# A change to a kernel

A Trainium2 kernel in Tile. Each change is traced through the code before it is run; then its result is given, and at the end why.

## The kernel

This version passes the check below. Parts that the changes do not touch are left out, as marked.

~~~python
from contextlib import ExitStack, nullcontext
from functools import partial
from itertools import chain
import concourse.bass as bass
import concourse.tile as tile
from concourse import mybir, bass_isa
from concourse.masks import make_identity
from concourse._compat import with_exitstack
F32 = mybir.dt.float32
F32R = mybir.dt.float32r
BF16 = mybir.dt.bfloat16
F8 = mybir.dt.float8e4
# ... lines 13 to 16 left out
PSUM = bass.MemoryType.PSUM
P = 128
D = 512
KD = D // P
# ... lines 21 to 27 left out
def kernel_body(
# ... lines 29 to 32 left out
    l1_w_self, l1_b_self, l1_w_nb, l1_b_nb, l1_w_comb, l1_b_comb,
# ... lines 34 to 36 left out
):
    nc = tc.nc
    N = x.shape[0]
    NT = -(-N // P)
    FULL = N // P
    H, HO = l2_w.shape[0], l2_w.shape[2]
# ... lines 43 to 45 left out
    def rows(t):
        return min(P, N - t * P)
    def bcast(vec, n):
        return bass.AP(tensor=vec.tensor, offset=vec.offset, ap=[[0, P], [1, n]])
    const = ctx.enter_context(tc.tile_pool(name="const", bufs=1))
    big = ctx.enter_context(tc.tile_pool(name="big", bufs=1))
    dram = ctx.enter_context(tc.tile_pool(name="dram", bufs=1, space=bass.MemoryType.DRAM))
# ... lines 53 to 64 left out
    rkeep = const.tile([P, NT], F32, name="rkeep")
# ... lines 66 to 68 left out
    r0_dram = dram.tile([N, D], F32, name="r0_dram")
    x1_dram = dram.tile([N, D], F32, name="x1_dram")
    z1_dram = dram.tile([N, D], F32, name="z1_dram")
    x2_dram = dram.tile([N, D], F32, name="x2_dram")
    x3_dram = dram.tile([N, D], F32, name="x3_dram")
    x1_words = dram.tile([N, 2 * D], U16, name="x1_words")
    x2_words = dram.tile([N, 2 * D], U16, name="x2_words")
    o_dram = dram.tile([N, D], F32, name="o_dram")
    oT_dram, rc_dram = [], []
    few = N - (NT - 1) * P
    LAST, TWIN = NT - 1, 32
# ... lines 80 to 84 left out
    def pe(ins):
        for i in ins.ins if isinstance(ins.ins, tuple) else (ins.ins,):
            if behind:
                tc.add_manual_dep(i, behind[0], mybir.DependencyInfo(
                    mybir.DependencyClass.NoSync, mybir.DependencyReason.DATA), reason="order")
            behind[:] = [i.name]
    def as_it_comes(ins):
        return ins
    def layer_norm(pool, y, n, dst, on_scalar=False):
        st = pool.tile([P, 6], F32, name="ln_st")
        nc.vector.bn_stats(st[:n], y)
        mv = pool.tile([P, 2], F32, name="ln_mv")
        nc.vector.bn_aggr(mv[:n], st[:n])
# ... lines 98 to 104 left out
        nc.scalar.activation(dst, y, AF.Identity, bias=mv[:n, 0:1], scale=rs[:n])
    copied = []
    def transposed(pool, psum, src, n, name, order=as_it_comes):
        ps = psum.tile([P, KD, P], F32, name="ps_tr")
        for k in range(KD):
            order(nc.tensor.transpose(ps[:, k, :n], src[:, k * P:(k + 1) * P], ident[:n, :n]))
        dst = pool.tile([P, KD, P], F32, name=name)
        copied[:] = [nc.scalar.copy(dst[:, :, :n], ps[:, :, :n])]
        return dst
    def store_words(room, dst, t, u):
        if t == LAST:
# ... lines 116 to 120 left out
        got = ahead.tile([P, D], F32, name="rows", bufs=3).bitcast(U16).rearrange("p (k n) -> p k n", n=P)
        nc.sync.dma_start_transpose(got, src[t * P:t * P + P, :])
        return got
    def joined(words):
        dst = ahead.tile([P, KD, P], F32, name="xT")
        nc.scalar.copy(dst.rearrange("p k n -> p (k n)").bitcast(U16).rearrange("p (x h) -> p x h", h=2),
                       words.rearrange("p (h k) n -> p (k n) h", h=2))
        return dst
    def from_words(words, src, psum):
        got = early(2, NT, lambda t: turned_words(words, t) if t < LAST else fetched(src, t, few))
        return early(0, NT, lambda t: joined(got(t)) if t < LAST else transposed(ahead, psum, got(t), few, "xT"))
    def transpose_weight(room, psum, dst, src, queues=(nc.sync,)):
        for ki in range(KD):
            queues[ki % len(queues)].dma_start(room[ki], src[ki * P:(ki + 1) * P, :])
        for ki in range(KD):
            ps = psum.tile([P, KD, P], F32, name="ps_tr")
            for ko in range(KD):
                pe(nc.tensor.transpose(ps[:, ko, :], room[ki][:, ko * P:(ko + 1) * P], ident))
            yield nc.vector.tensor_copy(dst[:, :, ki * P:(ki + 1) * P], ps)
    fast = ctx.enter_context(ExitStack())
    ahead = fast.enter_context(tc.tile_pool(name="ahead", bufs=2))
    def weight_tile():
        return ahead.tile([P, KD, 2, D // 2 + H], F32, name="w", bufs=1)
    def weight():
        return weight_tile().rearrange("p k a c -> p (k a c)")[:, :KD * D].rearrange("p (k c) -> p k c", k=KD)
    def early(first, n, make):
        made = {}
        def get(i, **how):
            for j in range(len(made), min(i + first + 1, n)):
# ... lines 150 to 152 left out
    def load_weight(dst, src, queue):
        queue.dma_start(dst, src.rearrange("(k p) c -> p k c", p=P))
    def fetched(src, t, n, pool=ahead, name="rows", bufs=None, log=None):
        x_ = pool.tile([P, D], F32, name=name, bufs=bufs or (3 if pool is ahead else None))
        ins = nc.sync.dma_start(x_[:n], src[t * P:t * P + n, :])
        if log is not None:
            log.append(ins)
# ... lines 160 to 172 left out
        return nc.vector.scalar_tensor_tensor(dst, u, 0.01, u, op0=OP.mult, op1=OP.max)
    with ExitStack() as phase:
        yp = phase.enter_context(tc.tile_pool(name="y", bufs=1))
# ... lines 176 to 182 left out
        weight2 = yp.tile([P, KD, D], F32, name="weight2")
# ... lines 184 to 189 left out
        yH, yL = (partial(part_of, i) for i in range(2))
        ps_tr = phase.enter_context(tc.tile_pool(name="ps_tr", bufs=2, space=PSUM))
        ps_mm = phase.enter_context(tc.tile_pool(name="ps_mm", bufs=1, space=PSUM))
        ps_a = phase.enter_context(tc.tile_pool(name="ps_a", bufs=4, space=PSUM))
        sums = lambda dtype=F32, shape=(P, D): ps_a.tile(list(shape), dtype, name="acc", tag="acc")
        sm = phase.enter_context(tc.tile_pool(name="l01", bufs=2))
# ... lines 196 to 200 left out
        def keep_y(t, n, pm):
            highs[t] = nc.scalar.copy(yH(t)[:n], pm[:n])
            if t == LAST:
                low = slice(TWIN, TWIN + n)
                nc.scalar.copy(yL(t)[low], pm[low])
                return nc.vector.tensor_sub(yH(t)[low], pm[low], yL(t)[low].bitcast(F32))
            return nc.vector.tensor_sub(yL(t)[:n], pm[:n], yH(t)[:n].bitcast(F32))
        def halves(j):
            return (yH,) if j == LAST else (yH, yL)
        def product(xT, n, w, which, order=as_it_comes, pm=None):
            pm = ps_mm.tile([P, D], F32, name=f"pm{which}") if pm is None else pm
            if n == few and order is as_it_comes:
                nc.gpsimd.memset(xT[:, :, n:32], 0.0)
                for k in range(KD):
                    nc.tensor.matmul(pm[32 * k:32 * k + 32], xT[:, k, :32], w[:, k, :], start=True, stop=True)
                u = sm.tile([P, D], F32, name="u")
                nc.scalar.copy(u, pm)
                pm = sums()
                nc.tensor.matmul(pm[:TWIN + few], groups4[:, :TWIN + few], u, start=True, stop=True)
                return pm
            m = n
            if n == few:
                m = TWIN + n
                nc.gpsimd.memset(xT[:, :, n:TWIN], 0.0)
                nc.gpsimd.tensor_copy(xT[:, :, TWIN:m], xT[:, :, :n])
            for k in range(KD):
                order(nc.tensor.matmul(pm[:m], xT[:, k, :m], w[:, k, :], start=(k == 0), stop=(k == KD - 1)))
# ... lines 228 to 235 stand in the diff
            return m
        def count(i, m, c0=0, c1=N, to=None):
            t, n = turns[i], rows(turns[i])
            nc.scalar.activation(m[:n, c0:c1], m[:n, c0:c1], AF.Sigmoid, bias=gate[:n], scale=STEP,
                                 accum_out=cnts[:n, t:t + 1] if to is None else to[:n])
        def place(i, m, places, part, of):
            n = rows(turns[i])
            c0, c1 = N * part // of, N * (part + 1) // of
            nc.vector.tensor_tensor_scan(places[:n, :c1 - c0], m[:n, c0:c1], over[:n].to_broadcast([n, c1 - c0]),
                                         places[:n, c0 - N * (part - 1) // of - 1:][:, :1] if part else -KEEP - 0.5,
                                         OP.add, OP.min)
            return nc.vector.tensor_mul(m[:n, c0:c1], m[:n, c0:c1], places[:n, :c1 - c0])
        def turn_here(i, m, psum, order=as_it_comes):
            t, n = turns[i], rows(turns[i])
            for g0 in range(0, NT, G):
                g1 = min(g0 + G, NT)
                ps = psum()
                for j in range(g0, g1):
                    w = rows(j)
                    order(nc.tensor.transpose(ps[:w, j - g0, :n], m[:n, j * P:j * P + w], identb[:n, :n]))
                parts = [(P, g0, min(g1, FULL))] + ([(rows(FULL), FULL, NT)] if g1 > FULL else [])
                for w, a, b in parts:
                    if a < b:
                        nc.scalar.activation(maskT[:w, a:b, t * P:t * P + n], ps[:w, a - g0:b - g0, :n], AF.Sign,
                                             saturate=False)
                yield
        def turn(i, m, into):
            nc.sync.dma_start_transpose(into, m)
        def signs(i, into):
            t, n = turns[i], rows(turns[i])
            for w, a, b in [(P, a, min(a + G, FULL)) for a in range(0, FULL, G)] + [(few, FULL, NT)]:
                nc.scalar.activation(maskT[:w, a:b, t * P:t * P + n], into[:w, a:b, :n], AF.Sign, saturate=False)
                yield
        def twins(a, b):
            b = min(b * P, N)
            nc.gpsimd.dma_start(maskT[TWIN:TWIN + few, LAST, a * P:b], maskT[:few, LAST, a * P:b])
        with ExitStack() as ph:
            st = ph.enter_context(tc.tile_pool(name="l0a", bufs=1))
            wnT, wlT = weight(), weight2
            room = [maskT[:, G + k, :4 * D].bitcast(F32) for k in range(2 * KD)]
            fetches = []
            xs = early(2, NT, lambda t: fetched(x, t, rows(t), log=fetches))
            xTs = early(0, NT, lambda t, order=as_it_comes: transposed(ahead, ps_tr, xs(t), rows(t), "xT", order))
            warm = sums()
            for _ in range(8):
                pe(nc.tensor.matmul(warm[:, :P], ones, ones, start=True, stop=True))
            first_weights = list(transpose_weight(room[:KD], ps_tr, wnT, l0_w_nb, (nc.sync, nc.scalar)))
            line_weights = transpose_weight(room[KD:], ps_tr, wlT, l0_w_line)
            lows = {}
            xT = xTs(0, order=pe)
            lows[0] = keep_y(0, P, product(xT, P, wnT, 0, pe))
            xT = xTs(1, order=pe)
            weights_made = [next(line_weights) for _ in range(2)][0]
            pm = product(xT, P, wnT, 0, pe, sums())
            with tc.issue_after(list(line_weights)[-1].ins):
                lows[1] = keep_y(1, P, pm)
            b_line = bias(bcast(l0_b_line, D))
            def mask_tile():
                return st.tile([P, NT * P], BF16, name="m", bufs=3)
            def mask_rows(i):
# ... lines 296 to 302 stand in the diff
            def by_dma(i):
                return i % 2 == 0 and i < HERE - 2
            def turned_tile():
                return end_tile(BF16)[:, :NT * P].rearrange("p (t n) -> p t n", n=P)
            masks = early(1, HERE, mask_rows)
            intos = {}
            def turn_next(i):
                if not by_dma(i):
                    for _ in turn_here(i, masks(i), lambda: sums(BF16, (P, G, P)), pe):
                        pass
                    return
                assert len(intos) < 2
                intos[i] = turned_tile()
                with tc.issue_after(fetches[-1].ins):
                    turn(i, masks(i), intos[i])
                due.append((t + 2, i))
            def signs_of(i, t):
                with tc.issue_after(highs[t].ins):
                    for _ in signs(i, intos.pop(i)):
                        pass
            masks(0)
            nc.gpsimd.memset(maskT[:, NT - 1, :], 0.0)
            nc.gpsimd.memset(maskT[:, :, N:], 0.0)
            counted = turned = 0
            due, stored = [], {}
            for t in range(NT):
                n = rows(t)
                if t == END:
                    assert not due and turned >= HERE - 2
                    ends[:] = [end_tile(F32R) for _ in range(2)]
                    for y in (yH, yL):
                        nc.gpsimd.memset(y(LAST).bitcast(F32), 0.0)
                if t > 1:
                    lows[t] = keep_y(t, n, product(xTs(t, order=pe), n, wnT, 0, pe, sums() if t % 2 else None))
                xT = xTs(t)
                if t + 1 < NT:
                    xTs(t + 1, order=pe)
                while due and due[0][0] <= t:
                    signs_of(due.pop(0)[1], t)
                while turned < min(HERE, counted - (t + 2 < NT and not by_dma(turned))):
                    turn_next(turned)
                    turned += 1
                now = counted < min(HERE, -(-t * HERE // (NT - 4)))
                if now:
                    with tc.issue_after(stored[t - 1].ins) if t > 2 else nullcontext():
                        m = masks(counted)
                    places = st.tile([P, N // 2], BF16, name="places", bufs=1)
                    with tc.issue_after(highs[t].ins), tc.issue_after(copied[0].ins):
                        count(counted, m)
                    with tc.issue_after(lows[t].ins):
                        place(counted, m, places, 0, 2)
                pm = product(xT, n, wlT, 1, pe, None if t % 2 else sums())
                u = sm.tile([P, D], F32, name="u")
                low = nc.vector.tensor_add(u[:n], pm[:n], b_line[:n])
                stored[t] = nc.gpsimd.dma_start(r0_dram[t * P:t * P + n, :], u[:n])
                if now:
                    with tc.issue_after(low.ins):
# ... lines 360 to 367 stand in the diff
            def kept(b, j):
                w = (b[1] - b[0]) * P
                g = 4 * P // w
                kT = st.tile([P, 4 * P], F32R, name="kT", bufs=2).rearrange("p (g n) -> p g n", g=g)
                made = nc.scalar.activation(kT, maskT[:, j:j + g, b[0] * P:b[0] * P + w], AF.Relu, scale=-1.0)
                return [kT[:, i, :] for i in range(g)], made
            def other_masks():
                def room(i):
# ... lines 376 to 393 stand in the diff
                    rest = more[:, i % 2:i % 2 + 1]
                    count(i, m, N // 2, N, rest)
                    nc.vector.tensor_add(cnts[:n, t:t + 1], cnts[:n, t:t + 1], rest[:n])
# ... lines 397 to 415 stand in the diff
            def reciprocals(ts_):
                nc.vector.tensor_scalar(has[:, ts_], cnts[:, ts_], 0.5, None, op0=OP.is_gt)
                one = rkeep[:, ts_]
                nc.vector.tensor_scalar(one, cnts[:, ts_], KEEP, 1.0, op0=OP.min, op1=OP.max)
                nc.vector.reciprocal(one, one)
            def finish(ts_, us):
                r0s = early(1, len(ts_), lambda i: fetched(r0_dram, ts_[i], rows(ts_[i])))
                for i, t in enumerate(ts_):
                    n, u, r0 = rows(t), us[t], r0s(i)
                    nc.vector.tensor_add(u[:n], u[:n], b_nb[:n])
                    leaky(u[:n], u[:n])
                    with tc.issue_after(low.ins):
                        leaky(r0, r0)
                    nc.gpsimd.dma_start(r0, x[t * P:t * P + n, :], accum_op=OP.add)
                    yield
                    nc.vector.scalar_tensor_tensor(u[:n], u[:n], has[:n, t:t + 1], r0, op0=OP.mult, op1=OP.add)
                    layer_norm(sm, u[:n], n, u[:n])
                    nc.gpsimd.dma_start(x1_dram[t * P:t * P + n, :], u[:n])
# ... lines 434 to 476 stand in the diff
                    w_src, w_view, a_srcs, heads = atts[layer]
                    ab, wr = spare[:, s // KD % 2, :], spare[:, 2 + s % 2, :]
                    if k == 0:
                        nc.sync.dma_start(ab.rearrange("p (h o) -> p h o", h=heads), a_srcs[i])
                    nc.sync.dma_start(*w_view(wr, w_src, k))
                    return ab, wr
                nxt = load(0)
                yield
                for s, (layer, i, k) in enumerate(steps):
                    (ab, wr), nxt = nxt, load(s + 1) if s + 1 < len(steps) else None
                    heads = atts[layer][3]
                    nc.vector.tensor_mul(wr, wr, ab)
                    nc.vector.tensor_reduce(wa[:, layer, k, i, :heads],
                                            wr.rearrange("p (h o) -> p h o", h=heads), AX.X, OP.add)
# ... lines 491 to 508 stand in the diff
                            nc.tensor.matmul(pa[t], kT[:, (t - b[0]) * P:(t - b[0] + 1) * P], y(j),
# ... lines 510 to 531 stand in the diff
                            nc.vector.tensor_scalar(maskT[:, p, :], maskT[:, p, :], 0.0, None, op0=OP.not_equal,
# ... lines 533 to 539 stand in the diff
                nc.gpsimd.dma_start(z1_dram[t * P:t * P + n, :], u[:n])
                next(todo, None)
            for _ in both:
                pass
        with ExitStack() as ph:
            st = ph.enter_context(tc.tile_pool(name="l1b", bufs=2))
            for t in range(NT):
                n = rows(t)
                x1 = fetched(x1_dram, t, n, st, "x1")
                z1 = fetched(z1_dram, t, n, st, "z1")
                pa = sums()
                for g0 in range(0, NT, G):
                    g1 = min(g0 + G, NT)
                    mf = st.tile([P, G, P], F32R, name="mf")
                    nc.scalar.copy(mf[:, :g1 - g0, :], maskT[:, g0:g1, t * P:(t + 1) * P])
                    for j in range(g0, g1):
                        for y in halves(j):
                            nc.tensor.matmul(pa, mf[:, j - g0, :], y(j),
                                             start=(j == 0 and y is yH), stop=(j == LAST))
                u = sm.tile([P, D], F32, name="u")
                nc.vector.scalar_tensor_tensor(u[:n], pa[:n], rdeg[:n, t:t + 1], z1, op0=OP.mult, op1=OP.add)
                nc.vector.scalar_tensor_tensor(u[:n], u[:n], 0.0, x1, op0=OP.max, op1=OP.add)
                layer_norm(sm, u[:n], n, u[:n])
                nc.gpsimd.dma_start(x2_dram[t * P:t * P + n, :], u[:n])
                store_words(x1, x2_words, t, u)
# ... lines 565 to 582 left out
    cuts = [-((-NT * i) // nb) for i in range(nb + 1)]
    blocks = list(zip(cuts[:-1], cuts[1:]))
    def last_rows(cuts, skip):
        for g in (2, 3):
            for a, z in cuts:
                c0, c1 = a * P, min(z * P, N)
                nc.sync.dma_start(maskT[g * TWIN:g * TWIN + few, LAST, c0:c1 - skip], maskT[:few, LAST, c0 + skip:c1])
# ... lines 590 to 609 left out
    def project(name, source, layer, v_dram, cuts, turned=None, first=None):
        w_src, w_view, _, heads = atts[layer]
# ... lines 612 to 619 left out
        with ExitStack() as ph:
            sm = ph.enter_context(tc.tile_pool(name=f"{name}_s", bufs=2))
            ps_tr = ph.enter_context(tc.tile_pool(name=f"{name}_ptr", bufs=2, space=PSUM))
            ps_v, ps_mm = (ph.enter_context(tc.tile_pool(name=f"{name}_{k}", bufs=2, space=PSUM))
                           for k in (("pv", "pmm") if first else ("pmm", "pv")))
            if not first:
                ps_v, ps_mm = ps_mm, ps_v
            xs = early(1, NT, lambda t: source(sm, t, rows(t)))
            xTs = (early(0, NT, lambda t: transposed(ahead, ps_tr, xs(t), rows(t), "xT")) if source else
                   from_words(x2_words, x2_dram, ps_tr))
# ... lines 630 to 634 left out
            def keep_v(t):
                n = rows(t)
                vrow = sm.tile([heads, P], F32, name="vrow")
                ps = ps_v.tile([P, P], F32, name="ps_v")
                nc.tensor.transpose(ps[:heads, :n], bs[t][:n, :heads], ident[:n, :n])
                scaled["v"] = nc.scalar.activation(vrow[:, :n], ps[:heads, :n], AF.Exp, scale=ALPHA - 1.0)
                nc.scalar.dma_start(v_dram[:, t * P:t * P + n], vrow[:, :n])
            for t in range(NT):
                n = rows(t)
                xT = xTs(t)
                if t + 1 < NT:
                    xTs(t + 1)
                pm = [ps_mm.tile([P, D // 2 + H], F32, name=f"pm{a}") for a in range(2)]
                m = n
                if t == LAST:
                    m = 3 * TWIN + n
                    nc.gpsimd.memset(xT[:, :, n:TWIN], 0.0)
                    nc.gpsimd.tensor_copy(xT[:, :, TWIN:2 * TWIN], xT[:, :, :TWIN])
                    nc.gpsimd.tensor_copy(xT[:, :, 2 * TWIN:m], xT[:, :, :TWIN + n])
                for k in range(KD):
                    for a in range(2):
                        nc.tensor.matmul(pm[a][:m, :D // 2 + heads], xT[:, k, :m], w[:, k, a, :D // 2 + heads],
# ... lines 657 to 660 left out
                nc.vector.tensor_copy(d, pm[1][:n, D // 2:D // 2 + heads])
                b = bs[t] = sm.tile([P, H], F32, name="b")
                nc.vector.tensor_scalar(b[:n, :heads], pm[0][:n, D // 2:D // 2 + heads], -RANGE, RANGE,
                                        op0=OP.max, op1=OP.min)
                d2 = d if m == n else pm[1][:m, D // 2:D // 2 + heads]
                nc.scalar.activation(ecol[:m, t, :heads], d2, AF.Exp, scale=ALPHA)
                nc.scalar.activation(ucol[:m, t, :heads], d2, AF.Exp, scale=1.0 - ALPHA)
                with tc.issue_after(scaled[t - 1].ins) if first and t else nullcontext():
                    made = first(t) if first else None
                for a in range(2):
                    to, src = R2[:m, t, a * D // 2:(a + 1) * D // 2], pm[a][:m, :D // 2]
                    if heads > 1:
                        with tc.issue_after(made.ins) if made else nullcontext():
# ... lines 674 to 676 left out
                    else:
                        scaled[t] = nc.scalar.activation(to, src, AF.Copy, scale=ecol[:m, t, 0:1])
                if heads > 1:
                    nc.scalar.activation(vcol[:n, t, :], b[:n, :], AF.Exp, scale=ALPHA - 1.0)
                    for g in (1, 3) if t == LAST else ():
                        at = slice(g * TWIN, g * TWIN + n)
# ... lines 683 to 685 left out
                a, z = next(c for c in cuts if c[0] <= t < c[1])
                if t == z - 1:
                    if heads > 1:
# ... lines 689 to 695 left out
                        if z == NT:
                            at_last = pairs_c[:, LAST]
# ... lines 698 to 702 left out
                            for a_, z_ in ((TWIN, 2 * TWIN), (2 * TWIN, P)):
                                nc.gpsimd.memset(parts_m[a_:z_, LAST], 0.0)
# ... lines 705 to 711 left out
    class Weights:
# ... lines 713 to 723 left out
        def weights(self, b, h, j, v, skip=0, e=None):
            c0, w = self.blocks[b][0] * P, self.width(b) - skip
            if e is None:
# ... lines 727 to 738 left out
        def first(self, t):
# ... lines 740 to 745 left out
            self.early.append(self.weights(0, i % 2, i // 2, self.vs[i % 2]))
            return self.made
        def above(self, b, h, j, e, skip=0):
            w = self.width(b) - skip
            c = self.pool.tile([P, self.W], F8, name="c", bufs=11)
            nc.scalar.activation(c[:, :w], e[:, :w], AF.Sigmoid, bias=bcol[:, j, h:h + 1], scale=STEP, saturate=False)
            return c
    for i, (a, z) in enumerate(blocks):
        oT_dram.append(dram.tile([D, (z - a) * P], F32, name=f"oT_dram{i}"))
        rc_dram.append(dram.tile([H, 12 * P], F32, name=f"rc_dram{i}"))
    def heads_attention(name, att, as_rows, exps, meanwhile={}):
        with ExitStack() as ph:
            ps_o = ph.enter_context(tc.tile_pool(name=f"{name}_po", bufs=4, space=PSUM))
            ps_d = ph.enter_context(tc.tile_pool(name=f"{name}_pd", bufs=1, space=PSUM))
            ps_t = ph.enter_context(tc.tile_pool(name=f"{name}_pt", bufs=1, space=PSUM))
            ps_s = ph.enter_context(tc.tile_pool(name=f"{name}_ps", bufs=1, space=PSUM))
            sm = ph.enter_context(tc.tile_pool(name=f"{name}_sm", bufs=2))
# ... lines 763 to 770 left out
            def copied(p):
                dT = sm.tile([P, Q], F32, name="dT")
                nc.scalar.copy(dT, p[:, :Q])
                return dT
            sums = ps_s.tile([P, 512], F32, name="sums")
            of_c = sums[:, :24 * H].rearrange("p (t g q h) -> p t g q h", t=3, g=4, q=2)
            of_m = sums[:, 24 * H:48 * H].rearrange("p (b t g h) -> p b t g h", b=2, t=3, g=4)
# ... lines 778 to 793 left out
            def divisors(b, p, pair):
                for i, j, hs, cs in pair:
                    if j == LAST:
# ... lines 797 to 802 left out
                    for h, c in zip(hs, cs):
# ... lines 804 to 806 left out
            def finish(b, h0, p, pair, oT, last):
                t0, t1 = att.blocks[b]
                nt = t1 - t0
                feats, w = slice(h0 * HO, (h0 + 2) * HO), att.width(b)
# ... lines 811 to 825 left out
                def turn(a0):
                    ps = got[a0] = ps_t.tile([P, 512], F32, name="ps_t").rearrange("p (t c) -> p t c", c=P)
                    for t in range(a0, min(a0 + 4, nt)):
                        n = rows(t0 + t)
                        pe(nc.tensor.transpose(ps[:n, t - a0, :], oT[:, a0 // 4, (t - a0) * P:(t - a0) * P + n], ident))
                def store(a0):
                    a1, full, ps = min(a0 + 4, nt), min(t1, FULL) - t0, got[a0]
                    o = (att.pool.tile([P, att.W], F32, name="e", bufs=5)[:, :KD * P].rearrange("p (t c) -> p t c", t=KD)
                         if last else ahead.tile([P, KD, P], F32, name="xT"))
                    for n, a, z in [(P, a0, min(a1, full)), (rows(NT - 1), max(a0, full), a1)]:
                        if a >= z:
                            continue
                        nc.scalar.copy(o[:n, a - a0:z - a0], ps[:n, a - a0:z - a0])
# ... lines 839 to 844 left out
                def spread():
                    ps = ps_t.tile([P, 512], F32, name="ps_t")
                    pe(nc.tensor.transpose(ps[:12 * H, :P], rcs[:, b].rearrange("p h t -> p (h t)"), ident))
                    r = late.tile([P, D], F32, name="spare", bufs=2)[:12 * H, :P]
                    nc.scalar.copy(r, ps[:12 * H, :P])
# ... lines 850 to 863 left out
            order = [*range(10), LAST, *range(10, LAST)]
            for r, (b, h0) in enumerate(runs):
# ... lines 866 to 869 left out
                po = [ps_o.tile([P, 512], F32, name="po", tag="po") for _ in parts]
# ... lines 871 to 874 left out
                for i_, j in enumerate(order):
                    if j == LAST:
# ... lines 877 to 880 left out
                    else:
                        es = [att.weights(b, h, j, v) if r or 2 * i_ + k >= att.many else att.early[2 * i_ + k]
                              for k, (h, v) in enumerate(zip(hs, vs))]
                        with tc.issue_after(exps.ins) if r == 0 and i_ < 2 else nullcontext():
                            cs = [att.above(b, h, j, e) for h, e in zip(hs, es)]
                    for i, (c0, c1) in enumerate(parts):
                        for k, (h, e) in enumerate(zip(hs, es)):
                            at, a = slice(0, P), c0
                            if j == LAST:
                                s_ = int(c0 >= SEG)
                                at, a = slice(TWIN * (2 * s_ + k), TWIN * (2 * s_ + k + 1)), c0 - SEG * s_
# ... lines 892 to 896 left out
                    pair.append((i_, j, hs, cs))
# ... lines 898 to 900 left out
                for i, (c0, c1) in enumerate(parts):
                    nc.scalar.copy(oT[:, i, :c1 - c0], po[i][:, :c1 - c0])
# ... lines 903 to 913 left out
    def elu(pool, dst, src, n, w):
        e = pool.tile([P, D], F32, name="spare", bufs=2)
        nc.vector.tensor_scalar(e[:n, :w], src, 0.0, None, op0=OP.min)
        nc.scalar.activation(e[:n, :w], e[:n, :w], AF.Exp)
        nc.vector.tensor_scalar(dst, src, 0.0, None, op0=OP.max)
        nc.vector.scalar_tensor_tensor(dst, e[:n, :w], -1.0, dst, op0=OP.add, op1=OP.add)
    def summed(sm, t, n):
        o = fetched(o_dram, t, n) if t < 2 else fetched(o_dram, t, n, sm, "o", 3)
        x2 = fetched(x2_dram, t, n, late, "spare", 2)
        b = next(i for i, (a, z) in enumerate(blocks) if a <= t < z)
# ... lines 924 to 926 left out
        x3 = o if t < 2 else ahead.tile([P, D], F32, name="rows", bufs=3)[:n]
# ... lines 928 to 931 left out
    def elu_turned(sm, t0, t1):
        if t0 < 3:
            o = ahead.tile([P, D], F32, name="rows", bufs=3).rearrange("p (k n) -> p k n", k=KD)
            rc = (ahead.tile([P, KD, P], F32, name="xT") if t0 < 2 else
                  late.tile([P, D], F32, name="spare", bufs=2).rearrange("p (k n) -> p k n", k=KD))
# ... lines 937 to 939 left out
        for b, (a, z) in enumerate(blocks):
            c0, c1 = max(a, t0), min(z, t1)
            if c0 < c1:
                w = sum(rows(t) for t in range(c0, c1))
                to, cols = slice((c0 - t0) * P, (c0 - t0) * P + w), slice((c0 - a) * P, (c0 - a) * P + w)
                with tc.issue_after(loads[-1].ins) if loads else nullcontext():
                    loads.append(nc.sync.dma_start(
                        o[:, :, to], oT_dram[b].rearrange("(k p) n -> p k n", p=P)[:, :, cols]))
                for q in range(2):
                    with tc.issue_after(loads[-1].ins):
                        loads.append(nc.sync.dma_start(
# ... lines 951 to 958 left out
    class Last:
        def __init__(self, ph, tag, flat, pool=None):
            self.ps_l = ph.enter_context(tc.tile_pool(name=f"{tag}ps_l4", bufs=3 if pool else 2, space=PSUM))
            self.sm = sm = ph.enter_context(tc.tile_pool(name=f"{tag}sm4", bufs=2))
            self.pool = pool
            ends = (0, KD * FF, KD * FF + KF * D, KD * FF + KF * D + KD * 512)
            self.lin1, self.lin2, self.hT = (flat[:, a:b].rearrange("p (k f) -> p k f", k=k)
                                             for a, b, k in zip(ends[:-1], ends[1:], (KD, KF, KD)))
            self.b1 = sm.tile([P, KF], F32, name="b1", bufs=1)
            self.b2 = sm.tile([P, D], F32, name="b2", bufs=1)
        def load(self, behind=None):
            with tc.issue_after(behind.ins) if behind else nullcontext():
# ... lines 971 to 975 left out
        def finish(self, sums, den, w, t0, t1):
# ... lines 977 to 979 left out
            for k in range(KD):
                nc.vector.tensor_mul(hT[:, k, :w], sums[k], rc[:, :w])
                elu(sm, hT[:, k, :w], hT[:, k, :w], P, w)
                if k % 2:
                    yield
            for c0 in range(t0, t1, 2):
                yield from self.mlp(c0, min(c0 + 2, t1), hT[:, :, (c0 - t0) * P:])
        def mlp(self, t0, t1, h):
            sm = self.sm
            w = sum(rows(t) for t in range(t0, t1))
            if self.pool:
                gT = weight().rearrange("p k (f n) -> p (k f) n", n=2 * P)
# ... lines 992 to 998 left out
            for f in range(KF):
# ... lines 1000 to 1004 left out
                if f % 2:
                    yield
            def end(t, n, pl):
                y = (self.pool or sm).tile([P, D], F32, name="xT")
# ... lines 1009 to 1012 left out
            for t in sorted(range(t0, t1), key=rows):
                n = rows(t)
                pl = self.ps_l.tile([P, 512], F32, name="pl")
                if n == few and self.pool:
# ... lines 1017 to 1021 left out
                    held = t, n, self.pool.tile([P, D], F32, name="xT")
                    nc.scalar.copy(held[2], pl)
                    continue
                for f in range(KF):
                    nc.tensor.matmul(pl[:n], gT[:, f, (t - t0) * P:(t - t0) * P + n], self.lin2[:, f, :],
                                     start=(f == 0), stop=(f == KF - 1))
                    if f == KF // 2 - 1:
# ... lines 1029 to 1032 left out
                        yield
                end(t, n, pl)
                yield
    quads = [(t, min(t + 4, NT)) for t in range(0, NT, 4)]
    def last_attention(ph, att, last):
        ps_n = ph.enter_context(tc.tile_pool(name="ps_n4", bufs=1, space=PSUM))
        ps_d = ph.enter_context(tc.tile_pool(name="ps_d4", bufs=1, space=PSUM))
        todo = iter(())
# ... lines 1041 to 1054 left out
        for b, (t0, t1) in enumerate(quads):
# ... lines 1056 to 1064 left out
            for j in range(NT):
                e = ahead_e[:, j] if b == end_b and j < AHEAD else weighed(b, j, v, acc)
                for k in range(KD):
                    at = slice(k * TWIN, k * TWIN + TWIN) if j == LAST else slice(0, P)
# ... lines 1069 to 1075 left out
                if 1 < j and (b + 1 < len(quads) or j < 16):
                    next(todo, None)
# ... lines 1078 to 1080 left out
            sums = [last.hT[:, k, :w] for k in range(KD)]
# ... lines 1082 to 1088 left out
            left, todo = todo, last.finish(sums, den[:, :w], w, t0, t1)
# ... lines 1090 to 1094 left out
        for _ in todo:
# ... lines 1096 to 1109 left out
    with tc.tile_pool(name="okp", bufs=1, space=PSUM) as pp, tc.tile_pool(name="oks", bufs=1) as sp:
# ... lines 1111 to 1119 left out
    def general(ctx):
# ... lines 1121 to 1133 left out
        with tc.tile_pool(name="gmask", bufs=2) as lp, tc.tile_pool(name="gps_tb", bufs=2, space=PSUM) as ps_tb:
            for t in range(NT):
# ... lines 1136 to 1141 left out
                for j in range(NT):
                    w = rows(j)
                    ps = ps_tb.tile([P, P], BF16, name="ps_tb")
# ... lines 1145 to 1151 left out
        def project(name, before, w_src, w_view, a_srcs, heads):
            o = D // heads
            with ExitStack() as ph:
                wp = ph.enter_context(tc.tile_pool(name=f"g{name}_w", bufs=1))
                sm = ph.enter_context(tc.tile_pool(name=f"g{name}_s", bufs=3))
                ps_tr = ph.enter_context(tc.tile_pool(name=f"g{name}_ptr", bufs=2, space=PSUM))
                ps_mm = ph.enter_context(tc.tile_pool(name=f"g{name}_pmm", bufs=2, space=PSUM))
# ... lines 1159 to 1167 left out
                for t in range(NT):
                    n = rows(t)
                    before(sm, t, n)
                    xT = transposed(sm, ps_tr, xa[:n, t, :], n, "xT")
                    pm = ps_mm.tile([P, D], F32, name="pm")
# ... lines 1173 to 1191 left out
        class Attention:
# ... lines 1193 to 1201 left out
            def row_max(self, b, h):
# ... lines 1203 to 1212 left out
                for c0 in range(t0, t1, 4):
                    c1 = min(c0 + 4, t1)
                    ps = self.ps_t.tile([P, 4, P], F32, name="ps_t")
# ... lines 1216 to 1230 left out
            def shifts(self, b):
                t0, t1 = self.blocks[b]
                nt, hs = t1 - t0, self.heads
                ts_ = slice(t0, t1)
# ... lines 1235 to 1252 left out
                for c0 in range(0, nt, 4):
                    c1 = min(c0 + 4, nt)
                    ps = self.ps_t.tile([P, 4, P], F32, name="ps_t")
# ... lines 1256 to 1261 left out
            def load_shifts(self, b, h):
                t0, _ = self.blocks[b]
                w = self.width(b)
                bc = self.pool.tile([P, 2, self.W], F32, name="bc", bufs=1)
# ... lines 1266 to 1268 left out
            def weights(self, b, h, j, bc):
                t0, _ = self.blocks[b]
# ... lines 1271 to 1279 left out
        def heads_attention(name, add):
            with ExitStack() as ph:
                ps_t = ph.enter_context(tc.tile_pool(name=f"g{name}_pt", bufs=2, space=PSUM))
                ps_o = ph.enter_context(tc.tile_pool(name=f"g{name}_po", bufs=2, space=PSUM))
                sm = ph.enter_context(tc.tile_pool(name=f"g{name}_sm", bufs=2))
                nb = 3
                cuts = [(NT * i) // nb for i in range(nb + 1)]
                att = Attention(ph, name, H, list(zip(cuts[:-1], cuts[1:])), ps_t)
                def main(b, h, bc, meanwhile):
# ... lines 1289 to 1304 left out
                    for c0 in range(t0, t1, 4):
                        c1 = min(c0 + 4, t1)
                        ps = ps_t.tile([P, 4, P], F32, name="ps_t")
# ... lines 1308 to 1329 left out
                for b in range(nb):
                    bc = att.load_shifts(b, 0)
                    for h in range(H):
                        nxt = att.load_shifts(b, h + 1) if h + 1 < H else None
                        main(b, h, bc, att.ahead(b + 1, h))
                        bc = nxt
# ... lines 1336 to 1340 left out
        with ExitStack() as ph:
            ps_t = ph.enter_context(tc.tile_pool(name="gps_t4", bufs=1, space=PSUM))
# ... lines 1343 to 1348 left out
            for b, (t0, t1) in enumerate(quads):
                bc, meanwhile, w = att.load_shifts(b, 0), att.ahead(b + 1, 0), att.width(b)
# ... lines 1351 to 1374 left out
def kernel(**inputs):
# ... lines 1376 to 1382 left out
    for name in _INS:
        a = _np.ascontiguousarray(inputs[name])
        arrays[f"in_{name}_dram"] = a
        args.append(nc.dram_tensor(f"in_{name}_dram", a.shape, _mybir.dt.from_np(a.dtype), kind="ExternalInput").ap())
    for i, (shape, dtype) in enumerate(_OUTS):
        dt = _mybir.dt.from_np(_np.dtype(dtype))
        args.append(nc.dram_tensor(f"out_{i}_dram", shape, dt, kind="ExternalOutput").ap())
# ... lines 1390 to 1394 left out
~~~

## The check

Each version is built for the chip and then run in the instruction-level simulator with its race detector on. The run must end, and the outputs must be finite and agree with the reference within bounds. A version can fail by a data race, a semaphore race, a deadlock, NaN or inf, wrong values, a read of memory that it has not written, or a refusal by the build. The simulator fills memory that was never written with NaN and refuses most reads of bytes that still belong to an earlier tile. Tile gives a tile its slot at its first write; tiles of one tag take their slots in the order in which the code first writes them, while other ready work may be reordered; a deadlock over slots is found when the kernel is built.

## Change 1, to the kernel above

~~~diff
--- before.py
+++ after.py
@@ -228,8 +228,7 @@
             return pm
         HERE = NT - 8
         cuts = [(b, min(b + 4, NT)) for b in range(0, NT, 4)]
-        cuts = cuts[-1:] + cuts[:-1]
-        turns = [t for b in cuts for t in range(*b)]
+        turns = range(NT)
         def load_mask(i, m):
             n = rows(turns[i])
             nc.gpsimd.dma_start(m[:n, :N], adj[turns[i] * P:turns[i] * P + n, :], max_dma_last_dim=N * 2)
@@ -296,7 +295,7 @@
                 m = mask_tile()
                 if i < 3:
                     with tc.issue_after(weights_made.ins):
-                        nc.vector.memset(m[:, (0 if rows(turns[i]) < P else N - 1):], 0.0)
+                        nc.vector.memset(m[:, N - 1:], 0.0)
                 else:
                     nc.gpsimd.memset(m[:, N:], 0.0)
                 return load_mask(i, m)
@@ -360,8 +359,7 @@
                         place(counted, m, places, 1, 2)
                     counted += 1
             with tc.issue_after(stored[LAST].ins):
-                twins(0, turns[HERE - 1] + 1)
-                twins(turns[0], NT)
+                twins(0, HERE)
         with ExitStack() as ph:
             st = ph.enter_context(tc.tile_pool(name="l0b", bufs=1))
             b_nb = bias(bcast(l0_b_nb, D), nc.sync)
@@ -376,18 +374,17 @@
                     r = (ahead.tile([P, 2 * KD * (D + 2 * H)], BF16, name="w", tag="w", bufs=1) if i % 2 else
                          st.tile([P, 2 * KD * D], BF16, name="spare", tag="spare"))
                     m = r[:, :NT * P]
-                    nc.gpsimd.memset(m[:, N:], 0.0)
+                    nc.gpsimd.memset(m[:, N if i < LAST else 0:], 0.0)
                     load_mask(i, m)
                     return m, r[:, NT * P:NT * P + N // 4 + 1]
                 got, left = {HERE: room(HERE)}, iter(())
                 into = weight2.rearrange("p k c -> p (k c)").bitcast(BF16)[:, :NT * P].rearrange("p (t n) -> p t n", n=P)
+                for _ in range(5):
+                    yield
                 for i in range(HERE, NT):
                     if i + 1 < NT:
                         got[i + 1] = room(i + 1)
                     m, places = got.pop(i)
-                    if i == HERE:
-                        for _ in range(5):
-                            yield
                     t, n = turns[i], rows(turns[i])
                     count(i, m, 0, N // 2)
                     yield
@@ -397,19 +394,21 @@
                     yield
                     for part in range(4):
                         place(i, m, places, part, 4)
+                        if part == 3:
+                            next(left, None)
+                        yield
+                    for _ in range(3):
                         next(left, None)
                         yield
                     for _ in left:
                         pass
-                    yield
-                    yield
                     turn(i, m, into)
                     left = chain(signs(i, into), map(twins, turns[i:i + 1], [turns[i] + 1]))
                     yield
-                    yield
-                    yield
-                for _ in left:
-                    yield
+                    if i < LAST:
+                        yield
+                        yield
+                signs_left.append(left)
                 nc.vector.tensor_scalar(iso, cnts, 0.5, None, op0=OP.is_lt)
                 nc.vector.tensor_scalar(rdeg, cnts, 1.0, None, op0=OP.max)
                 nc.vector.reciprocal(rdeg, rdeg)
@@ -434,43 +433,50 @@
                     yield
                     store_words(r0 if t % 2 or ts_ == range(*cuts[-1]) else words, x1_words, t, u)
                     yield
-            wnb, wself = [], weight2
+            made1, signs_left = [], []
             acc, words = (sm.tile([P, D], F32, name="u") for _ in range(2))
             bias1 = sm.tile([P, D], F32, name="bias1", bufs=1)
             def weights1():
-                spare = st.tile([P, KD, D], F32, name="spare", tag="spare")
-                first = weight()
-                order = [(w, m) for w in (l1_w_self, l1_w_nb) for m in range(KD)]
+                first, second = st.tile([P, KD, D], F32, name="spare", tag="spare"), weight2
+                bcs = []
+                order = [(w, m) for w in (l1_w_nb, l1_w_self) for m in range(KD)]
+                load_weight(first, l1_w_comb[D:2 * D, :], nc.sync)
                 nxt_rows = fetched(*order.pop(0), P)
                 nc.sync.dma_start(bias1, bcast(l1_b_comb, D))
-                for i, (b_in, wc, dst) in enumerate(((l1_b_self, first, wself),
-                                                     (l1_b_nb, spare, None))):
-                    bc = sm.tile([P, KD], F32, name="bc")
+                for b_in in (l1_b_nb, l1_b_self):
+                    bcs.append(sm.tile([P, KD], F32, name="bc"))
                     with nc.allow_non_contiguous_dma(reason="512 numbers, once"):
-                        nc.sync.dma_start(bc, b_in.rearrange("(k p) -> p k", p=P))
-                    load_weight(wc, l1_w_comb[i * D:(i + 1) * D, :], nc.sync)
-                    if i == 0:
-                        yield
-                    if dst is None:
-                        dst = weight()
-                        wnb.append(dst)
+                        nc.sync.dma_start(bcs[-1], b_in.rearrange("(k p) -> p k", p=P))
+                yield
+                for i, (bc, wc) in enumerate(zip(bcs, (first, second))):
+                    dst = weight() if i == 0 else st.tile([P, KD, D], F32, name="spare", tag="spare")
+                    made1.append(dst)
                     for m in range(KD):
+                        ps = ps_tr.tile([P, KD, P], F32, name="ps_tr").rearrange("p k n -> p (k n)")
                         xT = transposed(ahead, ps_tr, nxt_rows, P, "xT")
                         nxt_rows = fetched(*order.pop(0), P) if order else None
+                        if i == 0:
+                            next(signs_left[0] if m else iter(()), None)
                         yield
-                        nc.scalar.copy(dst[:, m, :], product(xT, P, wc, 1))
+                        nc.scalar.copy(dst[:, m, :], product(xT, P, wc, 1, pm=ps))
                         if i == 0 and m == 0:
                             nc.vector.tensor_scalar(acc, wc[:, 0, :], bc[:, 0:1], None, op0=OP.mult)
                         else:
                             nc.vector.scalar_tensor_tensor(acc, wc[:, m, :], bc[:, m:m + 1], acc,
                                                            op0=OP.mult, op1=OP.add)
+                        if i == 0 and m == KD - 2:
+                            for _ in signs_left[0]:
+                                pass
+                            load_weight(second, l1_w_comb[:D, :], nc.sync)
+                        elif i == 0 and m:
+                            next(signs_left[0], None)
                         yield
-                pm = ps_mm.tile([P, D], F32, name="pm1")
+                pm = ps_tr.tile([P, KD, P], F32, name="ps_tr").rearrange("p k n -> p (k n)")
                 nc.tensor.matmul(pm, ones, acc, start=True, stop=True)
                 nc.vector.tensor_add(bias1, pm, bias1)
                 yield
             def vectors():
-                spare = st.tile([P, KD, D], F32, name="spare", tag="spare")
+                spare = weight2
                 steps = [(layer, i, k) for layer in range(len(atts)) for i in range(2) for k in range(KD)]
                 def load(s):
                     layer, i, k = steps[s]
@@ -491,18 +497,25 @@
                     yield
             todo, both = iter(()), chain(other_masks(), weights1(), vectors())
             nxt, nxt_made = kept(cuts[0], 0)
-            kTs = []
+            kTs, us, copies = [], {}, []
+            banks = [sums, sums, sums, sums] + [partial(ps_mm.tile, [P, D], F32, name=f"pm{i}") for i in range(2)]
+            def copy_of(t, b, pa_t):
+                us[t] = st.tile([P, D], F32, name=f"u{t - b[0]}")
+                nc.scalar.activation(us[t][:rows(t)], pa_t[:rows(t)], AF.Copy, scale=rkeep[:rows(t), t:t + 1])
             for i, b in enumerate(cuts):
                 ts_ = range(*b)
-                pa = {t: sums() for t in ts_}
+                pa = {t: banks[t % 6]() for t in ts_}
                 for j in range(NT):
                     if not kTs:
                         kTs = nxt
-                        after = j + len(kTs)
-                        if after < NT:
-                            nxt, nxt_made = kept(b, after)
+                        following = j + len(kTs)
+                        if following < NT:
+                            nxt, nxt_made = kept(b, following)
                         elif i + 1 < len(cuts):
                             nxt, nxt_made = kept(cuts[i + 1], 0)
+                        with tc.issue_after(nxt_made.ins):
+                            while copies:
+                                copy_of(*copies.pop(0))
                     kT = kTs.pop(0)
                     for t in ts_:
                         for y in halves(j):
@@ -510,22 +523,20 @@
                                              start=(j == 0 and y is yH), stop=(j == LAST))
                     if j % 3:
                         next(todo, None)
-                    if i or j % 2:
+                    if len(ts_) > 2 or j % 2:
                         with tc.issue_after(nxt_made.ins):
                             next(both, None)
-                with tc.issue_after(nxt_made.ins):
-                    reciprocals(slice(*b))
-                us = {}
-                for t in ts_:
-                    n = rows(t)
-                    us[t] = st.tile([P, D], F32, name=f"u{t - b[0]}")
-                    nc.scalar.activation(us[t][:n], pa[t][:n], AF.Copy, scale=rkeep[:n, t:t + 1])
+                    if j == NT // 2:
+                        reciprocals(slice(*b))
+                copies = [(t, b, pa[t]) for t in ts_]
+                for _ in range(2):
+                    copy_of(*copies.pop(0))
                 todo = finish(ts_, us)
             xTs = from_words(x1_words, x1_dram, ps_tr)
             for t in range(NT):
                 n = rows(t)
                 xT = xTs(t)
-                low = keep_y(t, n, product(xT, n, wnb[0], 0, pm=sums()))
+                low = keep_y(t, n, product(xT, n, made1[0], 0, pm=sums()))
                 for p in {19: (16, 17), 20: (18, 19), 21: (20, 21)}.get(t, (t - 3,)):
                     if p >= 0:
                         with tc.issue_after(low.ins):
@@ -533,7 +544,7 @@
                                                     saturate=False)
                 if t + 1 < NT:
                     xTs(t + 1)
-                pm = product(xT, n, wself, 1, pm=sums())
+                pm = product(xT, n, made1[1], 1, pm=sums())
                 u = sm.tile([P, D], F32, name="u")
                 nc.vector.tensor_add(u[:n], pm[:n], bias1[:n])
                 next(both, None)
~~~

### Trace

1. The hunks in order.
- H1: `turns = range(NT)`; `cuts` stays in natural order, so the short tile LAST is the final turn.
- H2: the memset for `i < 3` covers `m[:, N - 1:]` only (tag `m`, 3 slots).
- H3: one call, `twins(0, HERE)`.
- H4: `room` zeroes all of `m` when `i == LAST`; five yields move before the loop.
- H5: yields re-spaced; the last `left` goes into `signs_left` undrained.
- H6: `weights1` uses `first` (tag `spare`), `second` = `weight2`, `dst` = `w` then `spare`; products go to `ps_tr` tiles; `vectors` uses `weight2`.
- H7: `pa` rotates over 4 `acc` slots plus `pm0`, `pm1`; some `copy_of` calls are deferred; `reciprocals` moves to `j == NT // 2`.
- H8: `made1[0]`, `made1[1]` replace `wnb[0]`, `wself`.

2. Sizes. N is not printed. The map `{19: (16, 17), 20: (18, 19), 21: (20, 21)}` finishes tiles up to 21, which gives NT = 22, LAST = 21, HERE = 14. `cuts` is (0,4), (4,8), (8,12), (12,16), (16,20), (20,22).

3. H1 to H4. Turns 0 to 13 are full tiles, so `load_mask` writes all 128 rows of `m[:, :N]` and the memset writes the tail. For i = 21, `room` zeroes the whole of `m` before the short load, so `turn(i, m, into)` reads written rows. `twins(0, 14)` covers columns of tiles 0 to 13. Tiles 14 to 21 get `twins(t, t+1)` from their `left` chain. These hunks are closed.

4. When are tiles 14 to 21 ready? `both` advances once per j in four-tile blocks, 22 steps per block. One turn i of `other_masks` yields 1 + 1 + 4 + 3 + 1 + 2 = 12 times; lines 390 to 393 are left out and may add to that. With the five opening yields, turn 14+k starts on step 6+12k.
- `cnts` of tile 16 is complete at step 31 and tile 19 at step 67. Block 4 calls `reciprocals` after step 88+12 = 100.
- Tile 15 completes at step 19. Block 3 calls at step 78.
- Tile 21 starts at step 90 and is counted at step 91. Block 5 starts after step 110.
- The signs of tile 19 are drained in turn 20, by about step 87. `kept(cuts[4], 0)` is issued near j = 21 of block 3: `w` = 512, `g` = 1, so at j = 21 `following` = 22 and the call comes before step 88. `for _ in left: pass` of turn 20 runs on step 78+9 = 87, at j = 20. The order holds by one step with the printed yields.

5. The last `left`. `turn` for i = 21 runs on step 99 and yields once. Step 100 appends to `signs_left`, writes `iso` and `rdeg`, and enters `weights1` up to its first yield. `signs_left[0]` exists before its use. Each m takes two steps: m = 0 takes 101 and 102, m = 1 takes 103 and 104, m = 2 takes 105 and 106. On step 106 `for _ in signs_left[0]: pass` drains the chain, `twins(21, 22)` included. `kept(cuts[5], 0)` is issued at j = 21 of block 4, before step 110. maskT columns of tile 21 are written by then, so this closes.

6. `weight2`. Its readers through `into` are drained before `load_weight(second, ...)` in program order, so the tracked write-after-read edge orders them. Half i = 1 reads `second` afterwards. `vectors` overwrites it after `weights1` ends. The pairing holds: `first` is `l1_w_comb[D:2*D]` with `l1_w_nb` and `l1_b_nb`, and `made1[0]` replaces `wnb[0]`.

7. Tags `spare` and `w`. Odd i uses `w` and even i uses `spare`, one slot each. `room(i+1)` is written at the start of turn i and, for i > 14, needs the slot of room i-1, whose last reader is `turn(i-1)`, already issued. Room 14 and room 15 are different tags. `first` follows room 20. `dst` = `weight()` follows room 21, whose transpose was issued at step 99. The i = 1 `dst` follows `first`, whose last readers are the product and the `acc` update of m = 3. No slot waits on later work.

8. `made1[1]` timing. Block 4 gives 22 steps, up to 110. Steps 107 and 108 finish m = 3 of i = 0. Step 109 appends `made1[1]`. Block 5 gives 11 steps at odd j, 111 to 121. The i = 1 half ends on step 116, and `bias1` is finished on step 117. All this precedes the layer 1 loop.

9. Tag `ps_tr`, two slots. `ps` is created before `transposed`, but slots come at first write. The transpose tile is written first and released by the scalar copy. `ps` is written by `product` on the next step and released by `nc.scalar.copy(dst...)`. Between the two steps, only `finish`, `kept` and the matmuls run, and the printed `finish` and `kept` lines use no `ps_tr`. With n = P the group starts with `start=(k == 0)` on a whole bank.

10. `banks[t % 6]`. Block 0 takes acc×4. Block 1 (t = 4 to 7) takes pm0, pm1, acc, acc. Block 2 takes acc, acc, pm0, pm1. Block 3 repeats block 0. After block 0, tiles 0 and 1 are copied at once, which frees two acc slots for 6 and 7. After block 1, pm0 and pm1 are copied at once; 6 and 7 are deferred while 8 and 9 take the slots of 2 and 3. After block 2, 8 and 9 are copied; the four acc slots are then free for 12 to 15, since 6 and 7 were copied at j = 0 of block 2. Deferred copies are traced at j = 0, before that block's matmuls. No cycle appears.

11. Deferred copies and `us`. `finish` starts only at j = 1 (`j % 3`), after `copies` is drained at j = 0, where `kTs` is empty. `u{t - b[0]}` has one slot, so the previous `finish` must be done. There are 14 steps per block at `j % 3`. `finish` has about four yields per tile, 16 for four tiles; lines 397 to 415 and part of 434 are not fully shown. The passing code has the same count, with blocks of four followed by blocks of four. The printed yields are one after the accumulate DMA, one after the x1 store and one after `store_words`, three per tile, 12 in all, which fits 14. Block 5 has two tiles, both copied at once.

12. `has` and `rkeep` at mid-block. `reciprocals` writes only slice `b`; the previous block's `finish` and its deferred copies read other columns.

13. Last block's `finish` against `from_words`. `store_words` tests `ts_ == range(*cuts[-1])`. In the passing code `cuts[-1]` was (16,20); now the final block is (20,22). `todo` advances once per t, and tiles 20 and 21 need six steps. `early(2, NT)` fetches tile 20 at about t = 17, long after step 6. `words` remains free for reuse. In `finish`, tile 21 now follows a full tile: `r0s` and `u[:n]` use `rows(t)`.

14. Forecast. No step reached a certain fault. The riskiest access is `kept(cuts[4], 0)` reading maskT columns of tile 19, closed by `for _ in left: pass` on step 87, one step ahead, provided the omitted lines add no yield. The yield tuning of step 4 fits that count exactly. The version is expected to pass.

Verdict before the run: it passes the check (chance of passing: 66 in 100).

### Result

The version passed the check. It also gave the right result on a Trainium2 chip.

## Why change 1 passed

A near version read memory that it had not written, or went out of bounds:

~~~text
RuntimeError: Attempt to read data for sbuf tensor w_2269 (id: 275) accessed memory that's potentially conflicting with
  - w_1890 (line 374, id: 225)
~~~

From that version to this one:

~~~diff
--- before.py
+++ after.py
@@ -375,5 +375,5 @@
                          st.tile([P, 2 * KD * D], BF16, name="spare", tag="spare"))
                     m = r[:, :NT * P]
-                    nc.gpsimd.memset(m[:, N:], 0.0)
+                    nc.gpsimd.memset(m[:, N if i < LAST else 0:], 0.0)
                     load_mask(i, m)
                     return m, r[:, NT * P:NT * P + N // 4 + 1]
~~~

The rule comes from the check and its message, not from a skill page: most reads of bytes that still belong to an earlier tile are refused.

`turns = range(NT)` makes the short tile LAST the final turn, inside `other_masks`. There `load_mask` fills only `m[:n, :N]`, while `turn` runs `nc.sync.dma_start_transpose(into, m)` over all 128 partitions. The line `nc.gpsimd.memset(m[:, N if i < LAST else 0:], 0.0)` writes the remaining rows first.

The near version keeps `m[:, N:]`, so in rows from `few` up the columns before N are never written under the new tile. With NT = 22, inferred from the map that ends at tile 21, i = 21 is odd and takes the one-slot tag `w`. That fits the message: `w_2269` is read while conflicting with `w_1890`, made on line 374, the `ahead.tile` line of `room`. The earlier tile is likely turn 19's room and the reader likely the transpose; the message names neither the turn nor the reader.

The `m[:, N:]` line was safe in the original kernel because `cuts[-1:] + cuts[:-1]` put LAST at turn 1. It was zeroed from column 0 there, and `room` saw full tiles only.

`signs` reads only `into[:w, a:b, :n]`, so the stale rows would likely go unused on a chip (not run).

The trace in hindsight. The forecast was right. Step 3 decided it: `room` zeroes all of `m` before the short load.

Step 4, "lines 390 to 393 are left out": they stand in the diff, and the 12 yields per turn are exact (10 in the last turn, as step 5 counts). Step 14's proviso is void.

Step 4, "holds by one step": `kept(cuts[4], 0)` reads only `maskT[:, 0:1]`, written by the first `next(left, None)` of turn 20 on step 83, five steps before step 88. Step 14 ranked this risk too high.

Step 11, "not fully shown": `finish` is fully printed, with three yields per tile.

Step 2 inferred NT = 22; the tag `w` in the message supports an odd LAST. Steps 9 and 13 rested on the left-out body of `store_words`. Step 13 also misplaces a test: `ts_ == range(*cuts[-1])` stands in the call inside `finish`, not in `store_words`. Its "tile 21 now follows a full tile" is no change: the block (20, 22) had that order before.

To carry over. When a reordering sends the short last tile down another path, list each reader there that takes all 128 partitions, such as a DMA transpose of the whole tile, and find who writes the rows beyond `n` under the new tile.
